# A change to a kernel

A Trainium2 kernel in Tile for eight cores. Each change is traced through the code before it is run; then its result is given, and at the end why.

## The inputs

From the reference program:

~~~python
kernel_name = 'mk_conv_attn_hybrid_d2_conv_nchw256_52d0c3'
~~~

The reference program's inputs, by name, type and shape, before any split over the cores:

~~~text
x: bfloat16 [1, 256, 48, 48]
L0_conv_Wq: bfloat16 [256, 256]
L0_conv_bq: bfloat16 [256]
L0_conv_Wk: bfloat16 [256, 256]
L0_conv_bk: bfloat16 [256]
L0_conv_Wv: bfloat16 [256, 256]
L0_conv_bv: bfloat16 [256]
L0_conv_Wo: bfloat16 [256, 256]
L0_conv_bo: bfloat16 [256]
L1_attn_W0: bfloat16 [256, 256]
L1_attn_b0: bfloat16 [256]
L1_attn_Ws: bfloat16 [256, 64]
L1_attn_bs: bfloat16 [64]
L1_attn_Wqkv: bfloat16 [256, 768]
L1_attn_bqkv: bfloat16 [768]
L1_attn_Wout: bfloat16 [256, 256]
L1_attn_bout: bfloat16 [256]
L1_ffn_Wg: bfloat16 [256, 8]
L1_ffn_bg: bfloat16 [8]
L1_ffn_W1: bfloat16 [8, 256, 1024]
L1_ffn_b1: bfloat16 [8, 1024]
L1_ffn_W2: bfloat16 [8, 1024, 256]
L1_ffn_b2: bfloat16 [8, 256]
~~~

## The kernel

This version passes the check below. Parts that the changes do not touch are left out, as marked.

~~~python
from contextlib import ExitStack
import concourse.bass as bass
import concourse.tile as tile
from concourse import mybir
from concourse.masks import make_identity
ACT = mybir.ActivationFunctionType
ALU = mybir.AluOpType
AX = mybir.AxisListType
F32 = mybir.dt.float32
BF = mybir.dt.bfloat16
I32 = mybir.dt.int32
U32 = mybir.dt.uint32
PSUM = bass.MemoryType.PSUM
GROUPS = [list(range(8))]
NPX = 2304
CAP = 128
LIMIT = 2.0 * (8.0 * 60.0) ** 2 / 1.05
T = 288
NQ = 1152
TT = 96
QT = 9
NSLOT = 81
SH = 256
XCH = ((0, 448, 288), (448, 704, 448), (1152, 704, 448), (1856, 448, 288))
def input_shard_spec():
    return {}
def kernel(tc, ins, outs):
    nc = tc.nc
    X = ins["x"].rearrange("a c h w -> (a c) (h w)")
    OUT = outs[0].rearrange("a c h w -> (a c) (h w)")
    w = {k: ins[k][:] for k in ins}
    def vec(name):
        return w[name].rearrange("(a n) -> a n", a=1)
    with tc.tile_pool(name="const", bufs=1) as cp, tc.tile_pool(name="work", bufs=1) as wk, tc.tile_pool(name="psT", bufs=1, space=PSUM) as pt:
        def pj(shape, dt=F32):
            return pt.tile(shape, dt, name="pj", tag="pj")
        dum = wk.tile([1, 2], F32, name="dum")
        nc.vector.memset(dum[:], 0.0)
        nc.scalar.activation(dum[:, 1:2], dum[:, 0:1], ACT.Exp)
        rows_e = cp.tile([6, 128], BF, name="rows_e")
        nc.scalar.dma_start(out=rows_e[0:2, :], in_=w["L0_conv_bk"].rearrange("(a n) -> a n", n=128))
        nc.scalar.dma_start(out=rows_e[2:6, :].rearrange("p (d n) -> p d n", d=2), in_=w["L0_conv_bq"].rearrange("(a b n) -> a b n", b=1, n=64).broadcast_to([4, 2, 64]))
        bvb = cp.tile([128, 256], BF, name="bvb")
        nc.scalar.dma_start(out=bvb[:], in_=vec("L0_conv_bv").broadcast_to([128, 256]))
        nhalf = cp.tile([128, 3, 1], F32, name="nhalf")
        nc.vector.memset(nhalf[:], -0.5)
        xs = cp.tile([128, 2, NPX], BF, name="xs")
        for off, n, a in XCH:
            nc.sync.dma_start(out=xs[:, :, off:off + n], in_=X[:, off:off + n].rearrange("(k p) n -> p k n", p=128))
        wz = cp.tile([128, 512], BF, name="wz")
        nc.vector.memset(wz[:], 0.0)
        idb = cp.tile([128, 128], BF, name="idb")
        make_identity(nc, idb[:])
        gm = cp.tile([128, 16, 8], F32, name="gm")
# ... lines 55 to 57 left out
        def load2(name, n, eng):
            t = cp.tile([128, 2, n], BF, name="ld_" + name)
            eng.dma_start(out=t[:], in_=w[name].rearrange("(k p) n -> p k n", p=128))
            return t
# ... lines 62 to 65 left out
        gmb = cp.tile([128, 128], F32, name="gmb")
        nc.gpsimd.tensor_scalar_mul(gmb[:], gm[:].rearrange("p a b -> p (a b)"), (NPX - n_act) / NPX)
        pid = nc.sync.partition_id()
        xo = cp.tile([128, 2, T], BF, name="xo")
        nc.sync.dma_start(out=xo[:], in_=X[:, bass.ds(pid * T, T)].rearrange("(k p) n -> p k n", p=128))
        xk = cp.tile([128, 2, SH], BF, name="xk")
        nc.sync.dma_start(out=xk[:], in_=X[:, bass.ds(pid * SH + SH, SH)].rearrange("(k p) n -> p k n", p=128))
        ones = cp.tile([128, 128], BF, name="ones")
        nc.gpsimd.memset(ones[:], 1.0)
        kvo = cp.tile([128, 2, 516], BF, name="kvo")
        kva = cp.tile([128, 18, 516], BF, name="kva")
        kvs, kvg = kva[:, 0:2], [kva[:, 2:10], kva[:, 10:18]]
        def vview(t, i):
            return t[:, i, 256:516].rearrange("p (h d) -> p h d", h=4)
# ... lines 80 to 88 left out
        rows = cp.tile([68, 128], BF, name="rows")
# ... lines 90 to 92 left out
        def loadrow(name, n):
            t = cp.tile([1, n], BF, name="row_" + name)
            nc.sync.dma_start(out=t[:], in_=vec(name))
            return t
        bob = cp.tile([TT, 256], BF, name="bob")
        nc.sync.dma_start(out=bob[:], in_=vec("L0_conv_bo").broadcast_to([TT, 256]))
        boutb = cp.tile([64, 256], BF, name="boutb")
        nc.sync.dma_start(out=boutb[:], in_=vec("L1_attn_bout").broadcast_to([64, 256]))
        xt = cp.tile([TT, 3, 256], F32, name="xt")
        xob = cp.tile([128, 2, T], F32, name="xob")
        bs_r = loadrow("L1_attn_bs", 64)
        bqkv_r = loadrow("L1_attn_bqkv", 768)
        bgb = cp.tile([TT, 8], BF, name="bgb")
        nc.sync.dma_start(out=bgb[:], in_=vec("L1_ffn_bg").broadcast_to([TT, 8]))
        b2n = cp.tile([8, 256], BF, name="b2n")
        nc.sync.dma_start(out=b2n[:], in_=w["L1_ffn_b2"])
        w1 = cp.tile([128, 8, 2, 1024], BF, name="w1")
        w2 = cp.tile([128, 8, 8, 256], BF, name="w2")
        junk = wk.tile([128, 512], BF, name="junk")
        stc = wk.tile([128, 4], F32, name="stc")
        aacc = [wk.tile([128, 2], F32, name="aacc%d" % c) for c in range(len(XCH) - 1)] + [stc[:, 2:4]]
        nblk = sum((n + 511) // 512 for _, n, _ in XCH)
        b0st = wk.tile([128, nblk, 6], F32, name="b0st")
        b1st = wk.tile([128, len(XCH), 6], F32, name="b1st")
        st1 = wk.tile([128, 2], F32, name="st1")
        xn = cp.tile([128, 2, 2 * SH + T], BF, name="xn")
        qd = cp.tile([128, QT, 4, 32], BF, name="qd")
        qdf = qd[:].rearrange("p t h n -> p (t h n)")
        wqT = cp.tile([128, 2, 4, 128], BF, name="wqT")
        wkT = cp.tile([128, 2, 256], BF, name="wkT")
        wvT = cp.tile([128, 2, 256], BF, name="wvT")
        woT = cp.tile([128, 2, 256], BF, name="woT")
        w0T = cp.tile([128, 2, 256], BF, name="w0T")
        cole = cp.tile([128, 6], F32, name="cole")
        cols = cp.tile([128, 64], F32, name="cols")
        b0c = cp.tile([128, 2], BF, name="b0c")
        boc = cp.tile([128, 2], F32, name="boc")
        wsr = cp.tile([128, 2, 64], BF, name="wsr")
        wsf = cp.tile([128, 2, 64], BF, name="wsf")
        wgf = cp.tile([128, 2, 8], BF, name="wgf")
        bws = cp.tile([1, 64], BF, name="bws")
        bwsb = cp.tile([TT, 64], F32, name="bwsb")
        wq2 = cp.tile([128, 2, 768], BF, name="wq2")
        bq2r = cp.tile([1, 768], BF, name="bq2r")
        woutm = cp.tile([128, 2, 4, 256], BF, name="woutm")
        mask4 = cp.tile([128, 4, 64], BF, name="mask4")
        osb = wk.tile([128, QT, 64], BF, name="osb")
        sel0 = cp.tile([8, 128], BF, name="sel0")
        iot = cp.tile([TT, 3, 8], F32, name="iot")
        cap = cp.tile([TT, CAP], BF, name="cap")
        ut = cp.tile([TT, TT], BF, name="ut")
        idw = cp.tile([TT, 3, TT + 8], BF, name="idw")
        idf = cp.tile([128, 128], F32, name="idf")
        engines = {mybir.EngineType.PE, mybir.EngineType.Activation, mybir.EngineType.DVE}
        po_ = tc.tile_pool(name="psO", bufs=1, space=PSUM, side="right")
        po = po_.__enter__()
        with tc.tile_pool(name="psA", bufs=2, space=PSUM) as pa, tc.tile_pool(name="pexp", bufs=7) as pe:
            def big(shape=(128, 2, 512), dt=F32):
                return pa.tile(list(shape), dt, name="s", tag="s")
            def warm(n, ps, rhs):
                for _ in range(n):
                    nc.tensor.matmul(ps[:, 0, 0:rhs.shape[-1]], wz[:, 0:128], rhs, start=True, stop=True)
            def transpose_w(dst, src, eng, ps):
                for co in range(2):
                    for ci in range(2):
                        nc.tensor.transpose(ps[:, ci, co * 128:(co + 1) * 128], src[:, co, ci * 128:(ci + 1) * 128], idb[:])
                eng(dst[:], ps[:])
            def proj_k(ps, off, co):
                for k in range(2):
                    nc.tensor.matmul(ps, wkT[:, k, co * 128:(co + 1) * 128], xn[:, k, off:off + SH], start=k == 0, stop=k == 1)
            def evac_k(dst, ps, co, eng):
                out, in_ = dst[:, :, co * 128:(co + 1) * 128], ps.rearrange("p (a n) -> p a n", a=2)
                if eng is nc.scalar:
                    nc.scalar.activation(out, in_, ACT.Identity, bias=cole[:, co:co + 1])
                else:
                    eng.tensor_scalar_add(out, in_, cole[:, co:co + 1])
            def proj_v(dst, ps, off):
                for i in range(2):
                    for k in range(2):
                        nc.tensor.matmul(ps[:, i * 256:(i + 1) * 256], xn[:, k, off + i * 128:off + (i + 1) * 128], wvT[:, k, :], start=k == 0, stop=k == 1)
                for i in range(2):
                    nc.vector.tensor_tensor(vview(dst, i)[:, :, 0:64], ps[:, i * 256:(i + 1) * 256].rearrange("p (h d) -> p h d", h=4), bvb[:].rearrange("p (h d) -> p h d", h=4), ALU.add)
# ... lines 175 to 189 left out
            def key_tile(i):
                return kva[:, i, :]
            ss = {}
            def ob(b, shape=(128, 512), dt=F32):
                return po.tile(list(shape), dt, name="o%d" % b, tag="o%d" % b)
            with tc.manual_schedule(engines=engines):
# ... lines 196 to 226 left out
                gs = wk.tile([128, 2, 2], F32, name="gs")
                ve = wk.tile([128, 2, 1], F32, name="gve")
                gr = wk.tile([128, 2, 1], F32, name="gr")
# ... lines 230 to 239 left out
                gm_ = wk.tile([128, 2, 1], F32, name="gnm")
# ... lines 241 to 298 left out
            def wo_T():
                wop = wk.tile([128, 2, 256], BF, name="wop")
                for co in range(2):
                    nc.vector.tensor_copy(wop[:, co, :].rearrange("p (m a d) -> p m a d", a=2, m=2), wo_n[:, co, :].rearrange("p (a m d) -> p m a d", a=2, m=2))
                ps = pj([128, 2, 256], BF)
                for co in range(2):
                    for m in range(2):
                        nc.tensor.transpose(ps[:, m, co * 128:(co + 1) * 128], wop[:, co, m * 128:(m + 1) * 128], idb[:])
                nc.vector.tensor_copy(woT[:], ps[:])
            ksq = xs[:].rearrange("p k n -> p (k n)").rearrange("p (i n) -> p i n", n=256)
            qsq = wk.tile([128, NQ], BF, name="qsq")
            halves = cp.tile([128, 2], BF, name="halves")
            flag = wk.tile([1, 1], I32, name="flag")
            nrm = wk.tile([128, 2], F32, name="nrm")
            nps = []
            def squares():
                nc.gpsimd.memset(halves[:], 0.0)
                for r in range(2):
                    nc.gpsimd.memset(halves[r * 64:(r + 1) * 64, r:r + 1], 1.0)
                nc.gpsimd.tensor_tensor(qsq[:], qdf, qdf, ALU.mult)
                nc.gpsimd.tensor_tensor(ksq[:, 0:2], kvs[:, :, 0:256], kvs[:, :, 0:256], ALU.mult)
                for a in range(2):
                    nc.gpsimd.tensor_tensor(ksq[:, 2 + 8 * a:10 + 8 * a], kvg[a][:, :, 0:256], kvg[a][:, :, 0:256], ALU.mult)
            def norms(part):
                if part == 0:
                    nps.append(pj([128, 128]))
                    for t in range(QT):
                        nc.tensor.matmul(nps[0][:, 72 + t:73 + t], qsq[:, t * 128:(t + 1) * 128], ones[:, 0:1], start=True, stop=True)
                for i in range(6 * part, 6 * part + 6):
                    for co in range(2):
                        nc.tensor.matmul(nps[0][:, 4 * i + 2 * co:4 * i + 2 * co + 2], ksq[:, i, co * 128:(co + 1) * 128], halves[:], start=True, stop=True)
                if part == 2:
                    nc.vector.tensor_reduce(nrm[:, 0:1], nps[0][:, 0:72], AX.X, ALU.max)
                    nc.vector.tensor_reduce(nrm[:, 1:2], nps[0][:, 72:81], AX.X, ALU.max)
            def bound():
                ps = pj([1, 2, 128])
                for c in range(2):
                    nc.tensor.matmul(ps[:, c, :], nrm[:, c:c + 1], idf[:], start=True, stop=True)
                m2 = wk.tile([1, 2, 1], F32, name="m2")
                nc.vector.tensor_reduce(m2[:], ps[:], AX.X, ALU.max)
                pr = wk.tile([1, 1], F32, name="pr")
                nc.vector.tensor_tensor(pr[:], m2[:, 0, :], m2[:, 1, :], ALU.mult)
                nc.vector.tensor_single_scalar(flag[:], pr[:], LIMIT, ALU.is_le)
            def fold_s():
                ps = pj([128, 2, 64])
                for c in range(2):
                    for k in range(2):
                        nc.tensor.matmul(ps[:, c, :], w0T[:, k, c * 128:(c + 1) * 128], ws_n[:, k, :], start=k == 0, stop=k == 1)
                nc.vector.tensor_copy(wsr[:], ps[:])
            def center(dst, src, n):
                ps = pj([128, 1, n])
                for k in range(2):
                    nc.tensor.matmul(ps[:, 0, :], ones[:], src[:, k, :], start=k == 0, stop=k == 1)
                nc.vector.scalar_tensor_tensor(dst[:], ps[:].broadcast_to([128, 2, n]), -1.0 / 256, src[:], ALU.mult, ALU.add)
            def fold_bs():
                ps = pj([1, 64])
                for k in range(2):
                    nc.tensor.matmul(ps[:], b0c[:, k:k + 1], ws_n[:, k, :], start=k == 0, stop=k == 1)
                nc.vector.tensor_tensor(bws[:], ps[:], bs_r[:], ALU.add)
                ps = pj([TT, 64])
                nc.tensor.matmul(ps[:], ones[0:1, 0:TT], bws[:], start=True, stop=True)
                nc.vector.tensor_copy(bwsb[:], ps[:])
            def fold_qkv(c, m):
                ps = pj([128, 384])
                for k in range(2):
                    nc.tensor.matmul(ps[:], w0T[:, k, c * 128:(c + 1) * 128], wqkv_n[:, k, m * 384:(m + 1) * 384], start=k == 0, stop=k == 1)
                nc.vector.tensor_copy(wq2[:, c, m * 384:(m + 1) * 384], ps[:])
            def fold_bq(m):
                ps = pj([1, 384])
                for k in range(2):
                    nc.tensor.matmul(ps[:], b0c[:, k:k + 1], wqkv_n[:, k, m * 384:(m + 1) * 384], start=k == 0, stop=k == 1)
                nc.vector.tensor_tensor(bq2r[:, m * 384:(m + 1) * 384], ps[:], bqkv_r[:, m * 384:(m + 1) * 384], ALU.add)
            def late_cols():
                ps = pj([128, 68], BF)
                nc.tensor.transpose(ps[:], rows[:], idb[:68, :68])
                nc.vector.tensor_copy(cols[:], ps[:, 0:64])
                nc.vector.tensor_copy(b0c[:], ps[:, 64:66])
                nc.vector.tensor_copy(boc[:], ps[:, 66:68])
                for c in range(2):
                    nc.gpsimd.tensor_scalar(xob[:, c, :], xo[:, c, :], boc[:, c:c + 1], None, ALU.add)
            def residual():
                ps = pj([TT, 3, 256], BF)
                for i in range(3):
                    for k in range(2):
                        nc.tensor.transpose(ps[:, i, k * 128:(k + 1) * 128], xo[:, k, i * TT:(i + 1) * TT], idb[:])
                for i in range(3):
                    nc.vector.tensor_tensor(xt[:, i, :], ps[:, i, :], bob[:], ALU.add)
            def late_const():
# ... lines 387 to 396 left out
                iot_i = cp.tile([TT, 8], I32, name="iot_i")
# ... lines 398 to 400 left out
                cap_i = cp.tile([TT, CAP], I32, name="cap_i")
# ... lines 402 to 415 left out
            with tc.manual_schedule(engines=engines):
                for n in range(NSLOT):
                    p = pe.tile([128, 2, 512], BF, name="p")
# ... lines 419 to 425 left out
            with tc.If(safe < 1):
                mx = wk.tile([128, QT, 1], F32, name="gmx")
                mt = wk.tile([128, QT, 1], F32, name="gmt")
                nc.vector.memset(mx[:], -3.0e38)
                kc = wk.tile([128, 1, 256], BF, name="kc")
# ... lines 431 to 439 left out
                nm = wk.tile([128, 2, 64], BF, name="nm")
# ... lines 441 to 445 left out
                nmt = wk.tile([128, 1, 128], BF, name="nmt")
                nc.vector.tensor_copy(nmt[:, 0, :], ps[:])
                pick = wk.tile([128, QT, 128], BF, name="pick")
# ... lines 449 to 455 left out
                kh = wk.tile([128, 1, 128], BF, name="kh")
                vh = wk.tile([128, 1, 130], BF, name="vh")
                with tc.For_i(0, 18, 1) as t:
                    with tc.For_i(0, 2, 1) as co:
                        nc.vector.tensor_copy(kh[:], kva[:, bass.ds(t, 1), bass.ds(co * 128, 128)])
                        nc.vector.tensor_copy(vh[:], kva[:, bass.ds(t, 1), bass.ds(co * 130 + 256, 130)])
                        for c in (0, 4, 8):
# ... lines 463 to 469 left out
                            p = pe.tile([128, 2, 512], BF, name="p")
# ... lines 471 to 476 left out
        with tc.tile_pool(name="psU", bufs=1, space=PSUM) as pu, tc.tile_pool(name="ffn", bufs=2) as fp, ExitStack() as late_pools:
            tk = [pu.tile([128, 512], F32, name="tk%d" % i, tag="tk%d" % i) for i in range(2)]
            accs = [pj([128, 512]), pu.tile([128, 512], F32, name="pu", tag="pu")]
            turns = {"m": 0, "h": 0}
            def pm(shape, dt=F32):
                return pb.tile(shape, dt, name="m", tag="m")
            def ph(shape, dt=F32):
                turns["p"] = turns.get("p", 0) + 1
                return (pu, pb)[turns["p"] % 2].tile(shape, dt, name="hp", tag="hp", bufs=1)
            def warm2(n, ps=None):
                if ps is None:
                    ps = ph([128, 256])[:]
                for _ in range(n):
                    nc.tensor.matmul(ps, wz[:, 0:128], wz[:, 0:256], start=True, stop=True)
            def ti(i):
                return tk[i // 2][0:TT, (i % 2) * 256:(i % 2) * 256 + 256]
            def tok(i):
                return slice(i * TT, (i + 1) * TT)
            def add_t(i, lhsT, rhs, stop=False):
                nc.tensor.matmul(ti(i), lhsT, rhs, start=False, stop=stop, skip_group_check=True)
            def add_c(c, lhsT, rhs, start=False):
                nc.tensor.matmul(accs[c][:, 0:T], lhsT, rhs, start=start, stop=False, skip_group_check=True)
            def stats(st, mv, r, split=False):
                def fin(i):
                    if split and i == 2:
                        nc.vector.tensor_tensor(r[:, i, :], mv[:, i, 0:1], mv[:, i, 0:1], ALU.mult)
                        nc.vector.scalar_tensor_tensor(r[:, i, :], mv[:, i, 1:2], 1e-5, r[:, i, :], ALU.add, ALU.subtract)
                    else:
                        nc.vector.bn_aggr(mv[:, i, :], st[:, i, :])
                        nc.vector.tensor_scalar_add(r[:, i, :], mv[:, i, 1:2], 1e-5)
                    nc.gpsimd.tensor_tensor(r[:, i, :], r[:, i, :], nhalf[0:TT, i, :], ALU.pow)
# ... lines 508 to 510 left out
                if split:
                    nc.scalar.activation(junk[0:TT, 0:256], ti(2), ACT.Copy, scale=1.0 / 256, accum_out=mv[:, 2, 0:1])
                    nc.scalar.activation(junk[0:TT, 0:256], ti(2), ACT.Square, scale=1.0 / 16, accum_out=mv[:, 2, 1:2])
                else:
                    nc.vector.bn_stats(st[:, 2, :], ti(2))
                fin(1)
                fin(2)
            def turn(dst, src, eng, i, pool):
                ps = pool([128, 2, TT], BF)
                for k in range(2):
                    nc.tensor.transpose(ps[:, k, :], src[:, i, k * 128:(k + 1) * 128], idb[:TT, :TT])
                return lambda: eng(dst[:, :, tok(i)], ps[:])
            vcopy, scopy = nc.vector.tensor_copy, nc.scalar.copy
            with tc.manual_schedule(engines=engines):
                for t, n in ((tk[0], 512), (tk[1], 256), (accs[0], T), (accs[1], T)):
                    nc.tensor.matmul(t[:, 0:n], wz[:, 0:128], wz[:, 0:n], start=True, stop=True, skip_group_check=True)
                warm2(6, pu.tile([128, 256], F32, name="hp", tag="hp", bufs=1)[:])
                rd = wk.tile([128, QT, 1], F32, name="rd")
                os_ = wk.tile([128, 7, 65], F32, name="os")
                f = "p a b -> p (a b)"
                o2 = o[2][:, 0:130].rearrange("p (j d) -> p j d", d=65)
                nc.scalar.copy(os_[:].rearrange(f), o[1][:, 0:455])
                scopy(tk[0][0:TT, :], xt[:, 0:2, :].rearrange("p a b -> p (a b)"))
                scopy(ti(2), xt[:, 2, :])
                for c in range(2):
                    scopy(accs[c][:, 0:T], xob[:, c, :])
                nc.vector.tensor_tensor(os_[:].rearrange(f), o[0][:, 0:455], os_[:].rearrange(f), ALU.add)
                nc.vector.reciprocal(rd[:, 0:7], os_[:, :, 64:65])
                nc.vector.reciprocal(rd[:, 7:9], o2[:, :, 64:65])
                nc.vector.tensor_tensor(osb[:, 0:7], os_[:, :, 0:64], rd[:, 0:7].broadcast_to([128, 7, 64]), ALU.mult)
                nc.vector.tensor_tensor(osb[:, 7:9], o2[:, :, 0:64], rd[:, 7:9].broadcast_to([128, 2, 64]), ALU.mult)
            po_.__exit__(None, None, None)
            pb = late_pools.enter_context(tc.tile_pool(name="psB", bufs=2, space=PSUM, side="right"))
            with tc.manual_schedule(engines=engines):
                oT = wk.tile([128, 2, QT, 32], BF, name="oT")
                for i in range(3):
                    ps = (pm, pm, ph)[i]([128, 3, 2, 32])
                    for t in range(3):
                        for a in range(2):
                            nc.tensor.matmul(ps[a * 64:(a + 1) * 64, t].rearrange("p m n -> p (m n)"), osb[:, 3 * i + t, :], idb[:, a * 64:(a + 1) * 64], start=True, stop=True)
                    (vcopy, scopy, vcopy)[i](oT[:, :, 3 * i:3 * i + 3, :].rearrange("p m t n -> p t m n"), ps[:])
                for i in range(3):
                    for k in range(2):
# ... lines 554 to 557 left out
                st1_ = wk.tile([TT, 3, 6], F32, name="ln1s")
                mv1 = wk.tile([TT, 3, 2], F32, name="ln1m")
                r1 = wk.tile([TT, 3, 1], F32, name="ln1r")
                stats(st1_, mv1, r1)
                x1 = wk.tile([TT, 3, 256], BF, name="x1")
                tT = wk.tile([128, 2, T], BF, name="tT")
                sl = wk.tile([TT, 3, 64], F32, name="sl")
                mx = wk.tile([TT, 3, 1], F32, name="mx")
                se = wk.tile([TT, 3, 64], BF, name="se")
                sm = wk.tile([TT, 3, 1], F32, name="sm")
                smr = wk.tile([TT, 3, 1], F32, name="smr")
                sw = wk.tile([TT, 3, 64], BF, name="sw")
                swr = wk.tile([TT, 3, 64], BF, name="swr")
                for c in range(2):
                    scopy(tT[:, c, :], accs[c][:, 0:T])
                warm2(3)
                ps = ph([TT, 3, 64])
                for i in range(3):
                    for c in range(2):
                        nc.tensor.matmul(ps[:, i, :], tT[:, c, tok(i)], wsf[:, c, :], start=c == 0, stop=c == 1)
                for i in range(3):
                    nc.scalar.activation(x1[:, i, :], ti(i), ACT.Identity, bias=mv1[:, i, 0:1], scale=-1.0)
                for i in range(3):
                    nc.vector.scalar_tensor_tensor(sl[:, i, :], ps[:, i, :], r1[:, i, :], bwsb[:], ALU.mult, ALU.add)
                    nc.vector.tensor_reduce(mx[:, i, :], sl[:, i, :], AX.X, ALU.max, negate=True)
                    nc.scalar.activation(se[:, i, :], sl[:, i, :], ACT.Exp, bias=mx[:, i, :], accum_out=sm[:, i, :])
                warm2(8)
                zp = pm([128, 3, 64])
                for i in range(3):
                    nc.vector.reciprocal(sm[:, i, :], sm[:, i, :])
                    nc.vector.scalar_tensor_tensor(smr[:, i, :], sm[:, i, :], -1.0, r1[:, i, :], ALU.mult, ALU.mult)
                    nc.vector.tensor_scalar(sw[:, i, :], se[:, i, :], sm[:, i, :], None, ALU.mult)
                    nc.vector.tensor_scalar(swr[:, i, :], se[:, i, :], smr[:, i, :], None, ALU.mult)
                    for c in (2, 0, 1):
                        lhsT = ones[0:TT, :] if c == 2 else x1[:, i, c * 128:(c + 1) * 128]
                        nc.tensor.matmul(zp[:, c, :], lhsT, (sw if c == 2 else swr)[:, i, :], start=i == 0 and c == 2, stop=i == 2 and c == 1, skip_group_check=True)
                    if i < 2:
                        warm2(1)
                zs = wk.tile([128, 192], BF, name="zs")
                vcopy(zs[:], zp[:].rearrange("p a b -> p (a b)"))
                zall = wk.tile([128, 8, 192], BF, name="zall")
                with tc.collective(replica_groups=GROUPS, shared_outs=[zall[:]], sems=1) as cc:
# ... lines 600 to 602 left out
                swT = wk.tile([64, T], BF, name="swT")
                ps = pm([64, T], BF)
                for i in range(3):
                    nc.tensor.transpose(ps[:, tok(i)], sw[:, i, :], idb[:TT, :TT])
                scopy(swT[:], ps[:])
                warm2(9)
                dsum, zsum = pm([128, 64]), pm([128, 2, 64])
                for r in range(8):
# ... lines 611 to 613 left out
                den = wk.tile([128, 64], F32, name="den")
                nc.vector.tensor_scalar_add(den[:], dsum[:], 1e-9)
                zb = wk.tile([128, 2, 64], BF, name="zb")
                scopy(zb[:], zsum[:])
                db = wk.tile([1, 64], BF, name="db")
                scopy(db[:], dsum[0:1, :])
                rden = wk.tile([128, 1, 64], F32, name="rden")
                nc.vector.reciprocal(rden[:, 0, :], den[:])
                mr = wk.tile([128, 4, 64], F32, name="mr")
                nc.vector.tensor_tensor(mr[:], mask4[:], rden[:].broadcast_to([128, 4, 64]), ALU.mult)
                warm2(2)
                def qkv(j, pool):
                    ps = pool([128, 2, 64])
                    for n in range(2):
                        m = slice((2 * j + n) * 128, (2 * j + n + 1) * 128)
                        for k in range(2):
                            nc.tensor.matmul(ps[:, n, :], wq2[:, k, m], zb[:, k, :], start=k == 0, stop=False)
                        nc.tensor.matmul(ps[:, n, :], bq2r[:, m], db[:], start=False, stop=True)
                    return ps
                qps_, kps, vps = qkv(0, ph), qkv(1, pm), qkv(2, pm)
                kT2 = wk.tile([128, 2, 64], BF, name="kT2")
                qm = wk.tile([128, 2, 4, 64], BF, name="qm")
# ... lines 636 to 643 left out
                vT = wk.tile([128, 2, 64], BF, name="vT")
                nc.vector.tensor_tensor(vT[:], vps[:], rden[:].broadcast_to([128, 2, 64]), ALU.mult)
                vw = wk.tile([128, 2, 2, 256], BF, name="vw")
# ... lines 647 to 653 left out
                smx = wk.tile([128, 4, 1], F32, name="smx")
                nc.vector.tensor_reduce(smx[:], sc[:], AX.X, ALU.max)
                sd = wk.tile([128, 4, 64], F32, name="sd")
# ... lines 657 to 661 left out
                sz = wk.tile([128, 4, 1], F32, name="sz")
                nc.vector.tensor_reduce(sz[:], sd[:], AX.X, ALU.add)
                nc.vector.reciprocal(sz[:], sz[:])
                sa = wk.tile([128, 4, 64], BF, name="sa")
                nc.vector.tensor_tensor(sa[:], sd[:], sz[:].broadcast_to([128, 4, 64]), ALU.mult)
                warm2(10)
                aT = wk.tile([128, 2, 128], BF, name="aT")
# ... lines 669 to 677 left out
                ms = wk.tile([64, 256], BF, name="ms")
# ... lines 679 to 684 left out
                st2_ = wk.tile([TT, 3, 6], F32, name="ln2s")
                mv2 = wk.tile([TT, 3, 2], F32, name="ln2m")
                r2 = wk.tile([TT, 3, 1], F32, name="ln2r")
# ... lines 688 to 696 left out
                x2 = wk.tile([TT, 3, 256], BF, name="x2")
                x2T = wk.tile([128, 2, T], BF, name="x2T")
                nmr = wk.tile([TT, 1], F32, name="nmr")
# ... lines 700 to 707 left out
                ev()
                warm2(3)
                ev = turn(x2T, x2, scopy, 2, ph)
                ev()
                warm2(3)
                lgs = wk.tile([TT, 3, 8], F32, name="lgs")
                t8 = wk.tile([TT, 3, 8], F32, name="t8")
                i8 = wk.tile([TT, 3, 8], U32, name="i8")
                for i in range(3):
                    nc.vector.scalar_tensor_tensor(lgs[:, i, :], lg[:, i, :], r2[:, i, :], bgb[:], ALU.mult, ALU.add)
                for i in range(3):
                    nc.vector.max(t8[:, i, :], lgs[:, i, :])
                for i in range(3):
                    nc.vector.max_index(i8[:, i, :], t8[:, i, :], lgs[:, i, :])
                i8f = wk.tile([TT, 3, 2], F32, name="i8f")
                vcopy(i8f[:], i8[:, :, 0:2])
                m12 = wk.tile([TT, 2, 3, 8], F32, name="m12")
                for c in range(2):
                    nc.vector.tensor_tensor(m12[:, c], iot[:], i8f[:, :, c:c + 1].broadcast_to([TT, 3, 8]), ALU.is_equal)
                mask = wk.tile([TT, 3, 8], BF, name="mask")
                nc.vector.tensor_tensor(mask[:], m12[:, 0], m12[:, 1], ALU.add)
                dlt = wk.tile([TT, 3, 1], F32, name="dlt")
                nc.vector.tensor_tensor(dlt[:], t8[:, :, 0:1], t8[:, :, 1:2], ALU.subtract)
                dm = wk.tile([TT, 3, 8], F32, name="dm")
                nc.vector.tensor_tensor(dm[:], m12[:, 0], m12[:, 1], ALU.subtract)
                up0 = {}
                def dense_up(t):
                    hp = cyc_h([128, T])
                    for k in range(2):
                        nc.tensor.matmul(hp[:], w1[:, 0, k, t * 128:(t + 1) * 128], x2T[:, k, :], start=k == 0, stop=k == 1)
                    up0[t] = fp.tile([128, T], BF, name="hf", bufs=8)
                    nc.scalar.activation(up0[t][:], hp[:], ACT.Gelu, bias=cols[:, t:t + 1])
                def cyc(tag, spare):
                    def f(shape, dt=F32):
                        turns[tag] += 1
                        if turns[tag] % 3 == 0:
                            return pu.tile(shape, dt, name=spare, tag=spare)
                        return (pm if tag == "m" else ph)(shape, dt)
                    return f
                cyc_m, cyc_h = cyc("m", "tk0"), cyc("h", "tk1")
                dense_up(0)
                dense_up(1)
                nc.scalar.activation(dlt[:], dlt[:], ACT.Tanh, scale=0.5)
                rk = cyc_m([TT, 4, 8])
                for i in range(3):
                    for j in range(i):
                        nc.tensor.matmul(rk[:, i, :], ones[0:TT, 0:TT], mask[:, j, :], start=j == 0, stop=False)
                    nc.tensor.matmul(rk[:, i, :], ut[:], mask[:, i, :], start=i == 0, stop=True)
                for i in range(3):
                    nc.tensor.matmul(rk[:, 3, :], ones[0:TT, 0:TT], mask[:, i, :], start=i == 0, stop=i == 2)
                s1 = wk.tile([TT, 3, 8], F32, name="s1")
                rkc = wk.tile([1, 7], F32, name="rkc")
                nc.vector.scalar_tensor_tensor(s1[:], rk[:, 0:3, :], 1.0, mask[:], ALU.add, ALU.mult)
                perms = {}
                vcopy(rkc[:], rk[0:1, 3, 1:8])
                cm = wk.tile([1, 1], F32, name="cm")
                fits = wk.tile([1, 1], I32, name="fits")
                def perm(s1e, shift=0.0, eng=nc.gpsimd):
                    pt_ = fp.tile([TT, 3, CAP], BF, name="perm", bufs=4)
                    for i in range(3):
                        if shift:
                            eng.tensor_scalar(pt_[:, i, :], cap[:], s1e[:, i, :], -shift, ALU.subtract, ALU.is_equal)
                        else:
                            eng.tensor_scalar(pt_[:, i, :], cap[:], s1e[:, i, :], None, ALU.is_equal)
                    return pt_
                def pick_in(pt_, eng):
                    ps = cyc_m([128, 2, CAP])
                    for k in range(2):
                        for i in range(3):
                            nc.tensor.matmul(ps[:, k, :], x2[:, i, k * 128:(k + 1) * 128], pt_[:, i, :], start=i == 0, stop=i == 2)
                    xg = fp.tile([128, 2, CAP], BF, name="xg")
                    return xg, lambda: eng(xg[:], ps[:])
                def spread_out(pt_, wcol):
                    ps = cyc_m([128, 3, TT + 8])
                    for i in range(3):
                        nc.tensor.matmul(ps[:, i, :], pt_[:, i, :], idw[:, i, :], start=True, stop=True)
                    g = fp.tile([128, 1], F32, name="g")
                    nc.vector.tensor_reduce(g[:], ps[:, :, TT + wcol], AX.X, ALU.add)
                    pw = fp.tile([128, 3, TT], BF, name="pw")
                    nc.vector.tensor_scalar(pw[:], ps[:, :, 0:TT], g[:], None, ALU.mult)
                    return pw
                def expert_up(xg, w1e, bcol):
                    hs = fp.tile([128, 8, CAP], BF, name="hs")
                    for t in range(8):
                        hp = cyc_h([128, CAP])
                        for k in range(2):
                            nc.tensor.matmul(hp[:], w1e[:, k, t * 128:(t + 1) * 128], xg[:, k, :], start=k == 0, stop=k == 1)
                        nc.scalar.activation(hs[:, t, :], hp[:], ACT.Gelu, bias=bcol[:, t:t + 1])
                    return hs
                def expert_down(hs, pw, w2e, last=False):
                    ps = cyc_m([128, 256])
                    for t in range(8):
                        nc.tensor.matmul(ps[:], hs[:, t, :], w2e[:, t, :], start=t == 0, stop=t == 7)
                    y = fp.tile([128, 256], BF, name="y")
                    if last:
                        vcopy(y[:, 0:128], ps[:, 0:128])
                        vcopy(y[:, 128:256], ps[:, 128:256])
                    else:
                        vcopy(y[:], ps[:])
                    for c in range(2):
                        add_c(c, y[:, c * 128:(c + 1) * 128], pw[:].rearrange("p i n -> p (i n)"))
                perms[1] = perm(s1[:, :, 1:2], eng=nc.vector)
                perms[2] = perm(s1[:, :, 2:3])
                for t in range(2, 5):
                    dense_up(t)
                g1 = wk.tile([TT, 3, 1], F32, name="g1")
                nc.vector.tensor_scalar(g1[:], dlt[:], 0.5, 0.5, ALU.mult, ALU.add)
                nc.vector.tensor_tensor(dm[:], dm[:], g1[:].broadcast_to([TT, 3, 8]), ALU.mult)
                nc.vector.tensor_tensor(idw[:, :, TT:TT + 8], dm[:], m12[:, 1], ALU.add)
                wdp = cyc_m([8, T], BF)
                for i in range(3):
                    nc.tensor.transpose(wdp[:, tok(i)], idw[:, i, TT:TT + 8], idb[:TT, :TT])
                wdT = wk.tile([8, T], BF, name="wdT")
                vcopy(wdT[:], wdp[:])
                dense_up(5)
                xg1, ev = pick_in(perms[1], vcopy)
                ps = cyc_m([128, T])
                nc.tensor.matmul(ps[:], sel0[:], wdT[:], start=True, stop=True)
                wb = wk.tile([128, T], BF, name="wb")
                vcopy(wb[:], ps[:])
                ev()
                xgs, pws = {1: xg1}, {}
                for t in range(6, 8):
                    dense_up(t)
                hws = []
                for t in range(8):
                    hw = fp.tile([128, T], BF, name="hw", bufs=8)
# ... lines 835 to 839 left out
                def up(e, t):
                    if t == 0:
                        hss[e] = fp.tile([128, 8, CAP], BF, name="hs")
                    hp = cyc_h([128, CAP])
                    for k in range(2):
                        nc.tensor.matmul(hp[:], w1[:, e, k, t * 128:(t + 1) * 128], xgs[e][:, k, :], start=k == 0, stop=k == 1)
                    nc.scalar.activation(hss[e][:, t, :], hp[:], ACT.Gelu, bias=cols[:, 8 * e + t:8 * e + t + 1])
                def down(e, ts):
                    for t in ts:
                        if t == 0:
                            dps[e] = cyc_m([128, 256])
                        nc.tensor.matmul(dps[e][:], hss[e][:, t, :], w2[:, e, t, :], start=t == 0, stop=t == 7)
                    if 7 in ts:
                        ys[e] = fp.tile([128, 256], BF, name="y")
                        if e < 7:
                            vcopy(ys[e][:], dps[e][:])
                        else:
                            vcopy(ys[e][:, 0:128], dps[e][:, 0:128])
                            vcopy(ys[e][:, 128:256], dps[e][:, 128:256])
                def out(e):
                    for c in range(2):
                        add_c(c, ys[e][:, c * 128:(c + 1) * 128], pws[e][:].rearrange("p i n -> p (i n)"))
                def pick(e, eng):
                    xgs[e], ev = pick_in(perms[e], eng)
                    ev()
                pick(2, vcopy)
                up(1, 0)
                up(1, 1)
# ... lines 868 to 874 left out
                pws[1] = spread_out(perms[1], 1)
                for e in range(3, 8):
                    perms[e] = perm(s1[:, :, e:e + 1])
                for e in range(1, 8):
                    fill = [lambda: down(e, (0, 1)), lambda: e > 1 and out(e - 1), lambda: down(e, (2, 3)), lambda: down(e, (4, 5)), lambda: down(e, (6, 7))]
                    for t in range(8):
                        if e < 7:
                            up(e + 1, t)
                        if t < 5:
                            fill[t]()
                        elif t == 5 and e < 6:
                            pick(e + 2, vcopy if e % 2 else scopy)
                        elif t == 6 and e < 7:
                            pws[e + 1] = spread_out(perms[e + 1], e + 1)
                out(7)
            fit = nc.values_load(fits[0:1, 0:1], min_val=0, max_val=1)
            with tc.If(fit < 1):
                kf = kva[:].rearrange("p i n -> p (i n)")
                w1e = kf[:, 0:2048].rearrange("p (a k n) -> p a k n", a=1, k=2)
                w2e = kf[:, 2048:4096].rearrange("p (a t n) -> p a t n", a=1, t=8)
                s1e = wk.tile([TT, 3, 1], F32, name="s1e")
                b1e = wk.tile([128, 1, 8], F32, name="b1e")
                with tc.For_i(1, 8, 1) as e:
                    nc.gpsimd.tensor_copy(w1e, w1[:, bass.ds(e, 1)])
                    nc.vector.tensor_copy(w2e, w2[:, bass.ds(e, 1)])
                    nc.vector.tensor_copy(s1e[:], s1[:, :, bass.ds(e, 1)])
                    nc.vector.tensor_copy(b1e[:], cols[:].rearrange("p (e t) -> p e t", t=8)[:, bass.ds(e, 1), :])
                    nc.vector.tensor_copy(idw[:, :, TT:TT + 1], idw[:, :, TT:TT + 8][:, :, bass.ds(e, 1)])
                    for p in range(1, (T + CAP - 1) // CAP):
                        pt_ = perm(s1e, float(p * CAP))
                        xg, ev = pick_in(pt_, vcopy)
                        ev()
                        expert_down(expert_up(xg, w1e[:, 0], b1e[:, 0]), spread_out(pt_, 0), w2e[:, 0])
            fo = wk.tile([128, 2, T], BF, name="fo")
            vcopy(fo[:, 0, :], accs[0][:, 0:T])
            scopy(fo[:, 1, :], accs[1][:, 0:T])
            fall = xs[:].rearrange("p k n -> p (k n)").rearrange("p (c r n) -> p c r n", r=8, c=2)
            with tc.collective(replica_groups=GROUPS, shared_outs=[fall[:, 0], fall[:, 1]], sems=2) as cc:
# ... lines 913 to 918 left out
~~~

## The check

Each version is built for the chip and then run in the instruction-level simulator with its race detector on. The run must end, and the outputs must be finite and agree with the reference within bounds. A version can fail by a data race, a semaphore race, a deadlock, NaN or inf, wrong values, a read of memory that it has not written, or a refusal by the build. The simulator fills memory that was never written with NaN and refuses most reads of bytes that still belong to an earlier tile. Tile gives a tile its slot at its first write; tiles of one tag take their slots in the order in which the code first writes them, while other ready work may be reordered; a deadlock over slots is found when the kernel is built. The race detector takes semaphore waits and drains, with what follows from them, as order. Queue order serves between TensorE's matmuls and transposes, except in the row-tile case below; on another engine it does not order a compute instruction's write after an earlier compute instruction's read, whatever the distance. It also counts as data races, when nothing orders them, two engines on one PSUM bank and 32-partition quadrant, reads included; two matmuls from different row tiles of one tiling mode into one bank and quadrant; and two Pool instructions in which different Q7 cores both read or both write the same 16 partitions, the cores being counted from each operand's start partition. A wait on an engine's compute instruction covers its earlier compute instructions. Most reads of SBUF or PSUM bytes last written under another tensor's name are refused, padding included.

## Change 1, to the kernel above

~~~diff
--- before.py
+++ after.py
@@ -534,11 +534,11 @@
                 scopy(ti(2), xt[:, 2, :])
                 for c in range(2):
                     scopy(accs[c][:, 0:T], xob[:, c, :])
+                nc.vector.reciprocal(rd[:, 7:9], o2[:, :, 64:65])
+                nc.vector.tensor_tensor(osb[:, 7:9], o2[:, :, 0:64], rd[:, 7:9].broadcast_to([128, 2, 64]), ALU.mult)
                 nc.vector.tensor_tensor(os_[:].rearrange(f), o[0][:, 0:455], os_[:].rearrange(f), ALU.add)
                 nc.vector.reciprocal(rd[:, 0:7], os_[:, :, 64:65])
-                nc.vector.reciprocal(rd[:, 7:9], o2[:, :, 64:65])
                 nc.vector.tensor_tensor(osb[:, 0:7], os_[:, :, 0:64], rd[:, 0:7].broadcast_to([128, 7, 64]), ALU.mult)
-                nc.vector.tensor_tensor(osb[:, 7:9], o2[:, :, 0:64], rd[:, 7:9].broadcast_to([128, 2, 64]), ALU.mult)
             po_.__exit__(None, None, None)
             pb = late_pools.enter_context(tc.tile_pool(name="psB", bufs=2, space=PSUM, side="right"))
             with tc.manual_schedule(engines=engines):
@@ -581,7 +581,7 @@
                     nc.vector.scalar_tensor_tensor(sl[:, i, :], ps[:, i, :], r1[:, i, :], bwsb[:], ALU.mult, ALU.add)
                     nc.vector.tensor_reduce(mx[:, i, :], sl[:, i, :], AX.X, ALU.max, negate=True)
                     nc.scalar.activation(se[:, i, :], sl[:, i, :], ACT.Exp, bias=mx[:, i, :], accum_out=sm[:, i, :])
-                warm2(8)
+                warm2(15)
                 zp = pm([128, 3, 64])
                 for i in range(3):
                     nc.vector.reciprocal(sm[:, i, :], sm[:, i, :])
@@ -730,6 +730,11 @@
                 nc.vector.tensor_tensor(dlt[:], t8[:, :, 0:1], t8[:, :, 1:2], ALU.subtract)
                 dm = wk.tile([TT, 3, 8], F32, name="dm")
                 nc.vector.tensor_tensor(dm[:], m12[:, 0], m12[:, 1], ALU.subtract)
+                nc.scalar.activation(dlt[:], dlt[:], ACT.Tanh, scale=0.5)
+                g1 = wk.tile([TT, 3, 1], F32, name="g1")
+                nc.vector.tensor_scalar(g1[:], dlt[:], 0.5, 0.5, ALU.mult, ALU.add)
+                nc.vector.tensor_tensor(dm[:], dm[:], g1[:].broadcast_to([TT, 3, 8]), ALU.mult)
+                nc.vector.tensor_tensor(idw[:, :, TT:TT + 8], dm[:], m12[:, 1], ALU.add)
                 up0 = {}
                 def dense_up(t):
                     hp = cyc_h([128, T])
@@ -747,7 +752,6 @@
                 cyc_m, cyc_h = cyc("m", "tk0"), cyc("h", "tk1")
                 dense_up(0)
                 dense_up(1)
-                nc.scalar.activation(dlt[:], dlt[:], ACT.Tanh, scale=0.5)
                 rk = cyc_m([TT, 4, 8])
                 for i in range(3):
                     for j in range(i):
@@ -777,7 +781,7 @@
                             nc.tensor.matmul(ps[:, k, :], x2[:, i, k * 128:(k + 1) * 128], pt_[:, i, :], start=i == 0, stop=i == 2)
                     xg = fp.tile([128, 2, CAP], BF, name="xg")
                     return xg, lambda: eng(xg[:], ps[:])
-                def spread_out(pt_, wcol):
+                def spread_of(pt_, wcol):
                     ps = cyc_m([128, 3, TT + 8])
                     for i in range(3):
                         nc.tensor.matmul(ps[:, i, :], pt_[:, i, :], idw[:, i, :], start=True, stop=True)
@@ -786,6 +790,8 @@
                     pw = fp.tile([128, 3, TT], BF, name="pw")
                     nc.vector.tensor_scalar(pw[:], ps[:, :, 0:TT], g[:], None, ALU.mult)
                     return pw
+                def spread_out(e):
+                    pws[e] = spread_of(perms[e], e)
                 def expert_up(xg, w1e, bcol):
                     hs = fp.tile([128, 8, CAP], BF, name="hs")
                     for t in range(8):
@@ -808,26 +814,21 @@
                         add_c(c, y[:, c * 128:(c + 1) * 128], pw[:].rearrange("p i n -> p (i n)"))
                 perms[1] = perm(s1[:, :, 1:2], eng=nc.vector)
                 perms[2] = perm(s1[:, :, 2:3])
-                for t in range(2, 5):
-                    dense_up(t)
-                g1 = wk.tile([TT, 3, 1], F32, name="g1")
-                nc.vector.tensor_scalar(g1[:], dlt[:], 0.5, 0.5, ALU.mult, ALU.add)
-                nc.vector.tensor_tensor(dm[:], dm[:], g1[:].broadcast_to([TT, 3, 8]), ALU.mult)
-                nc.vector.tensor_tensor(idw[:, :, TT:TT + 8], dm[:], m12[:, 1], ALU.add)
                 wdp = cyc_m([8, T], BF)
                 for i in range(3):
                     nc.tensor.transpose(wdp[:, tok(i)], idw[:, i, TT:TT + 8], idb[:TT, :TT])
                 wdT = wk.tile([8, T], BF, name="wdT")
                 vcopy(wdT[:], wdp[:])
-                dense_up(5)
+                dense_up(2)
+                dense_up(3)
                 xg1, ev = pick_in(perms[1], vcopy)
                 ps = cyc_m([128, T])
                 nc.tensor.matmul(ps[:], sel0[:], wdT[:], start=True, stop=True)
                 wb = wk.tile([128, T], BF, name="wb")
+                ev()
                 vcopy(wb[:], ps[:])
-                ev()
                 xgs, pws = {1: xg1}, {}
-                for t in range(6, 8):
+                for t in range(4, 8):
                     dense_up(t)
                 hws = []
                 for t in range(8):
@@ -872,21 +873,20 @@
                         add_c(c, w2[:, 0, t, c * 128:(c + 1) * 128], hws[t][:])
                     if t < 6:
                         up(1, t + 2)
-                pws[1] = spread_out(perms[1], 1)
+                spread_out(1)
                 for e in range(3, 8):
                     perms[e] = perm(s1[:, :, e:e + 1])
                 for e in range(1, 8):
-                    fill = [lambda: down(e, (0, 1)), lambda: e > 1 and out(e - 1), lambda: down(e, (2, 3)), lambda: down(e, (4, 5)), lambda: down(e, (6, 7))]
+                    fill = [lambda: down(e, (0, 1)), lambda: e < 6 and pick(e + 2, vcopy if e % 2 else scopy), lambda: down(e, (2, 3)), lambda: down(e, (4, 5)), lambda: down(e, (6, 7))]
                     for t in range(8):
                         if e < 7:
                             up(e + 1, t)
                         if t < 5:
                             fill[t]()
-                        elif t == 5 and e < 6:
-                            pick(e + 2, vcopy if e % 2 else scopy)
-                        elif t == 6 and e < 7:
-                            pws[e + 1] = spread_out(perms[e + 1], e + 1)
-                out(7)
+                        elif t == 5 and e < 7:
+                            spread_out(e + 1)
+                        elif t == 6 and e > 1:
+                            out(e - 1)
             fit = nc.values_load(fits[0:1, 0:1], min_val=0, max_val=1)
             with tc.If(fit < 1):
                 kf = kva[:].rearrange("p i n -> p (i n)")
@@ -904,7 +904,8 @@
                         pt_ = perm(s1e, float(p * CAP))
                         xg, ev = pick_in(pt_, vcopy)
                         ev()
-                        expert_down(expert_up(xg, w1e[:, 0], b1e[:, 0]), spread_out(pt_, 0), w2e[:, 0])
+                        expert_down(expert_up(xg, w1e[:, 0], b1e[:, 0]), spread_of(pt_, 0), w2e[:, 0])
+            out(7)
             fo = wk.tile([128, 2, T], BF, name="fo")
             vcopy(fo[:, 0, :], accs[0][:, 0:T])
             scopy(fo[:, 1, :], accs[1][:, 0:T])
~~~

### Trace

1. Hunks in order.
 - `o2` pair: `reciprocal(rd[:, 7:9])` and the `osb[:, 7:9]` product move ahead of the `os_` sum (DVE; PSUM `o[2]`; `rd`, `osb`).
 - `warm2(8)` becomes `warm2(15)` (one `hp` tile).
 - Tanh, `g1`, `dm` and the `idw[:, :, TT:TT + 8]` write move ahead of `dense_up(0)`.
 - `spread_out` is split into `spread_of(pt_, wcol)` and `spread_out(e)`.
 - `wdp` and `wdT` move ahead of `dense_up(2)`; `dense_up(4..7)` come later; `ev()` precedes the `wb` copy (tags `m`, `tk0`, `hp`, `tk1`, `hf`).
 - Expert loop: `pick(e + 2)` moves from t=5 to t=1, `spread_out(e + 1)` from t=6 to t=5, `out(e - 1)` from t=1 to t=6 (tags `xg`, `pw`, `y`, `perm`, `m`).
 - `out(7)` moves behind `tc.If(fit < 1)`.

2. The `o2` pair. `rd[:, 7:9]` is written by its reciprocal and read by the next DVE product; the read follows the write in the text, and Tile makes the wait. The Vector pages warn that the DRAIN does not make such a read safe, but the semaphore here is generated. `o2` is bank `o[2]`; ACT reads `o[1]` at that time, another bank. `rd[:, 0:7]` and `osb[:, 0:7]` are disjoint slices, each written before use. `po_.__exit__` still follows the last read of `o`. Nothing is lost.

3. `warm2(15)` takes one tile by `ph([128, 256])[:]` and writes it fifteen times with `start=True`. `turns["p"]` advances once, as with 8, so later parities are unchanged. `wz` is 512 wide and 256 are read. Only PE time grows.

4. The gate block. `dlt` is written by the subtract, then Tanh on ACT writes it in place, then `g1` on DVE reads it. `dm` is written just before and multiplied in place; the last line adds `m12[:, 1]`, already written, into `idw`. All printed readers of these columns (`wdp`, spread, the fallback) come later. Does ACT order block? DVE waits on Tanh, which waits only on the subtract, so there is no cycle. The identity part of `idw` belongs to late_const, which is left out; its columns are untouched here.

5. `cyc_m` sequence: `rk` 1 (m), `wdp` 2 (m), `pick_in(perms[1])` 3 (`tk0`), wb `ps` 4 (m). That was the order before as well. `rk` frees after the `s1` and `rkc` reads on DVE, both before any need of wb's slot. `wdp` transposes wait for `idw`, which waits for ACT and DVE work already issued. Then `vcopy(wdT)` precedes `matmul(ps[:], sel0[:], wdT[:])`. DVE runs `ev()` (reads the pick PSUM) and then the `wb` copy; PE issues the pick matmuls first, then wb's, so the orders agree. `hf` has `bufs=8` for eight `dense_up` tiles. Each `hp` is released by its own Gelu on ACT. No cycle forms.

6. Names. `spread_out(e)` closes over `pws`, assigned at `xgs, pws = {1: xg1}, {}` before the first call `spread_out(1)`. The fallback calls `spread_of(pt_, 0)`, which returns the `pw` it needs. The lambdas in `fill` run in the iteration that made them.

7. Loop by hand, `xg` (2 slots). At e, t=1, `pick(e + 2)` writes `xgs[e+2]`. `xgs[e+1]` is being read by `up(e+1, t)`; `xgs[e]` had its last read at `up(e, 7)` in iteration e-1. For e=1, `xgs[1]` ended with `up(1, 7)`, from `if t < 6: up(1, t + 2)`. So a slot is free at e=1, 4 and 5 alike. For e=6 and 7 no pick occurs.

8. `cyc_m` in the loop, counting the printed calls: pick(2) 5 (m), spread(1) 6 (`tk0`); e=1: dps 7 (m), pick 8 (m), spread 9 (`tk0`). While `dps[1]` is open from t=0 to t=4, the pick takes the other m slot, free once the previous pick was evacuated. e=6: dps 22 (m), spread 23 (m); e=7: dps 24 (`tk0`), after spread(6) was read by DVE. The groups lie in different banks, so one `start` does not clear another's bits. No hold crosses.

9. `perm` (4 slots). perms 1 to 4 fill them; perm 5 needs perms[1] released, by `spread_out(1)`. perm 6 needs perms[2] (spread at e=1, t=5), read by pick(6) at e=4. perm 7 needs perms[3] (spread at e=2), read at e=5. The releases precede the needs.

10. `y` (2 slots). `ys[e]` is written at t=4; `ys[e-1]` stays live until t=6; `ys[e-2]` was read by `out(e - 2)` at t=6 of iteration e-1. Two are enough.

11. `pw` (2 slots): is a third tile needed before a release? e=1: pws[1] and pws[2], two. e=2, t=5: `spread_out(3)` writes pws[3] while pws[1] waits for `out(1)` at t=6 and pws[2] for `out(2)`. So DVE's `tensor_scalar(pw[:], ...)` must wait for PE's `out(1)`, which stands later in the text. Does PE reach it without DVE? PE after the spread matmuls: `up(3, 6)`, needing an `hp` or `tk1` slot released by Gelu on ACT and `xgs[3]`, evacuated at e=1, t=1; then `out(1)`, needing `ys[1]` and pws[1], both written earlier. ACT's Gelus need only `hp`. So `out(1)` runs, pws[1] is released, and DVE proceeds. e=6: pws[7] waits likewise on `out(5)`. The wait is satisfiable per engine queue; releases depend on all accessors, known before scheduling. It would fail only if the three engines' lines were held to one global order, which no printed line shows.

12. `out(7)` behind the If. `ys[7]` and `pws[7]` now live across it. In the body p runs 1 and 2 (`(288 + 127) // 128 = 3`), so two `y` and two `pw` tiles are written while one slot of each is held. `ys[6]` and `pws[6]` were released by `out(6)` at e=7, t=6, leaving one slot each. The p=1 tiles end with their `add_c`, after which p=2 takes the same slot from the free pool. Nothing in the body waits for `out(7)`. The body overwrites `kva` and one `idw` column, neither read by `out(7)`.

13. Sums: `out(1..6)` at e=2..7, then `out(7)`; each once. `add_c` uses `start=False`, so the moved additions only change order. `vcopy(fo[:, 0, :], accs[0]...)` and the `scopy` of `accs[1]` follow `out(7)` in the text and wait on it.

14. Weighing. No unwritten read, lost sum or bank clash appears. The riskiest access is pws[e+1] at t=5 with both `pw` slots held; `elif t == 6 and e > 1: out(e - 1)` on PE closes it, depending on nothing DVE still owes. Next is the single slot in the fallback, closed by each pass's own `add_c`. A pass is forecast, with a slot deadlock as the remaining danger.

Verdict before the run: it passes the check (chance of passing: 69 in 100).

### Result

The version deadlocked.

~~~text
concourse.bass_interp.DeadlockException: Deadlock detected!
Tile pw_3414 (needed by I-3342, BassTileConditionalBlock from kernel.py::891) is waiting for a slot of tag 'pw' (without tag= or offset=, a tile's tag is its name) of pool 'ffn' (bufs=2); only 1 of that tag's slots is held (by pw_3301), but this control-flow block can't start until as many are free as its body uses.
If the tiles on a line above must be live at the same time, raise bufs= for their tag or give some of them another tag.
Core 0, ins I-3496, InstMatmult from kernel.py::498 deadlocked waiting for instruction I-3494, InstMatmult from kernel.py::498 to start in instruction I-3496
Core 0, ins I-3497, InstMatmult from kernel.py::498 deadlocked waiting for instruction I-3495, InstMatmult from kernel.py::498 to start in instruction I-3497
Core 0, ins I-3499, InstTensorCopy from kernel.py::910 deadlocked waiting for instruction I-3496, InstMatmult from kernel.py::498 to complete in instruction I-3499
Core 0, ins I-3500, InstTensorCopy from kernel.py::911 deadlocked waiting for instruction I-3497, InstMatmult from kernel.py::498 to complete in instruction I-3500
Core 0, ins I-3503, InstRemoteDMABroadcastHostgenTriggerAnt from kernel.py::914 deadlocked waiting for instruction I-3499, InstTensorCopy from kernel.py::910 to complete in instruction I-3503
Core 0, ins I-3504, InstRemoteDMABroadcastHostgenTriggerAnt from kernel.py::914 deadlocked waiting for instruction I-3500, InstTensorCopy from kernel.py::911 to complete in instruction I-3504
Core 0, ins I-3504, InstRemoteDMABroadcastHostgenTriggerAnt from kernel.py::914 deadlocked waiting for instruction I-3503, InstRemoteDMABroadcastHostgenTriggerAnt from kernel.py::914 to start in instruction I-3504
Core 0, ins I-3505, InstRemoteWaitInc from kernel.py::916 deadlocked waiting for instruction I-3503, InstRemoteDMABroadcastHostgenTriggerAnt from kernel.py::914 to complete in instruction I-3505
[cut]
~~~

## Trying a fix

The block of line 891 is `with tc.If(fit < 1)`. It needs `pw_3414`, while `pw_3301` still holds a slot of tag `pw`, which has two. The body builds `pw` for `p` = 1 and 2 and wants both slots free before it starts. The loop has spent `pws[6]` in `out(6)`, so the held tile is `pws[7]`, whose readers are the line 498 matmuls of `out(7)`. The change put that call behind the block: the block waits for the slot, and the release waits behind the block. Step 12 let `p` = 2 reuse one slot, but a block's slots are demanded at its entry. `ys[7]` holds one of two `y` slots in the same way. A repair must read both tiles before the block. Only the misplaced `out(7)` returns to the end of the schedule; extra slots would rest on unseen SBUF space.

~~~diff
--- before.py
+++ after.py
@@ -888,4 +888,5 @@
                         elif t == 6 and e > 1:
                             out(e - 1)
+                out(7)
             fit = nc.values_load(fits[0:1, 0:1], min_val=0, max_val=1)
             with tc.If(fit < 1):
@@ -906,5 +907,4 @@
                         ev()
                         expert_down(expert_up(xg, w1e[:, 0], b1e[:, 0]), spread_of(pt_, 0), w2e[:, 0])
-            out(7)
             fo = wk.tile([128, 2, T], BF, name="fo")
             vcopy(fo[:, 0, :], accs[0][:, 0:T])
~~~

With `out(7)` ahead of `values_load`, `pws[7]` and `ys[7]` are released before the block, so both slots of `pw` and of `y` are free at its entry. No space is added and every sum is still made once. The message counts only one `pw` slot held, so the loop's tight waits at t=5 and t=6 were resolved. The remaining danger is a race or a wrong value that the deadlock hid, which the reordered expert loop gives little cause for. Chance of passing: 90 in 100.

The patched version passed the check.

The pass confirms that with `out(7)` ahead of the block the build finds slots for `pw` and `y`, and that the reordered loop holds; the patched version was not run on a chip. Whether `y` alone would have blocked was not tested. The patch cures the fault and gives up only the late place of `out(7)`. Tags of their own for the fallback's `pw` and `y` could keep it, given SBUF space, so reading both tiles before the block is not the only repair, as the try had it.

## Why change 1 failed

The rule that decides is that a conditional block is scheduled as one discrete unit, so the slots its body uses have to be free at its entry. The message states the slot part of it. Before the change `out(7)` closed the expert loop, so no `pw` or `y` tile was still waiting for a reader when the block began.

On a chip. The build stops while the instructions are being ordered, so no program exists and nothing reaches a chip.

The trace in hindsight. Step 12 was at the place and had the arithmetic right, two `y` and two `pw` tiles with one slot of each held. It then closed with "after which p=2 takes the same slot from the free pool" and "Nothing in the body waits for `out(7)`".

That assumed, unchecked, that slots are granted tile by tile inside the conditional. Nothing in the body had to wait for `out(7)`: the block as a whole did. With the rule that the slots its body uses have to be free at its entry, the printed `bufs=2`, the two values of p, the new place of `out(7)` and the `accs` tiles into which both it and the body add suffice to show it.

Step 14 repeated the error by calling the single slot closed, and ranked the `pw` wait in step 11 as riskier. That wait is harmless: the patched version keeps it. The counts in steps 5 to 10 hold.

To carry over. When a tile's last reader moves past a `tc.If`, count per tag the tiles the body uses, with unrolled trips and up to `bufs` (the body's many `hp` tiles do share their slots), against `bufs` less those held across the block that the body does not use; up to that cap, a tile that could take an earlier one's slot inside the body still counts, as the `pw` of `p` = 2 did here.
